# A change to a kernel

A Trainium2 kernel in raw Bass. Each change is traced through the code before it is run; then its result is given, and at the end why.

## The inputs

From the reference program:

~~~python
kernel_name = 'mk_gnn_preln_d1_gnn_r8_93fdd7'
_drawn_inputs = setup_inputs
def setup_inputs(seed: int=0):
    np.random.seed(seed)
    _w = jnp.asarray
    def _rec_inputs():
        import jax
        import jax.numpy as jnp
        _gk = jax.random.key(seed)
        x = -0.000202 + 1 * jax.random.normal(jax.random.fold_in(_gk, 1), (6250, 128), jnp.float32)
        _s = jax.random.randint(jax.random.fold_in(_gk, 2), (100000,), 0, 6250, jnp.int32)
        _d = jax.random.randint(jax.random.fold_in(_gk, 3), (100000,), 0, 6250, jnp.int32)
        _loop = jnp.arange(6250, dtype=jnp.int32)
        src = jnp.concatenate([_s, _d, _loop])
        dst = jnp.concatenate([_d, _s, _loop])
        _o = jnp.argsort(dst, stable=True)
        src = src[_o]
        dst = dst[_o]
        edge_type_3 = jax.random.randint(jax.random.fold_in(_gk, 12), (206250,), 0, 3, jnp.int32)
        node_type_3 = jax.random.randint(jax.random.fold_in(_gk, 13), (6250,), 0, 3, jnp.int32)
        return (x, src, dst, edge_type_3, node_type_3)
    x, src, dst, edge_type_3, node_type_3 = _rec_inputs()
    def _L0_gnn_setup():
        import jax, jax.numpy as jnp
        import numpy as np
        N_NODES = 6250
        N_EDGES = 100000
        D = 128
        T = 3
        NODE_IN = D + T * D
        key = jax.random.key(seed)
        ks = jax.random.split(key, 8)
        scale = 0.05
        return {'node_feature': jax.random.normal(ks[0], (N_NODES, D), jnp.float32), 'W_e': jax.random.normal(ks[1], (T, D, D), jnp.float32) * scale, 'b_e': jnp.zeros((T, D), jnp.float32), 'W_n': jax.random.normal(ks[2], (T, D, NODE_IN), jnp.float32) * scale, 'b_n': jnp.zeros((T, D), jnp.float32), 'edge_src': jax.random.randint(ks[3], (N_EDGES,), 0, N_NODES, jnp.int32), 'edge_dst': jax.random.randint(ks[4], (N_EDGES,), 0, N_NODES, jnp.int32), 'edge_type': jax.random.randint(ks[5], (N_EDGES,), 0, T, jnp.int32), 'node_type': jax.random.randint(ks[6], (N_NODES,), 0, T, jnp.int32)}
    _L0_gnn_all = _L0_gnn_setup()
    _L0_gnn_in = {k: v for k, v in _L0_gnn_all.items() if k in ('W_e', 'b_e', 'W_n', 'b_n')}
    del _L0_gnn_all
    return {'x': x, 'src': src, 'dst': dst, 'edge_type_3': edge_type_3, 'node_type_3': node_type_3, 'L0_gnn_W_e': _L0_gnn_in['W_e'], 'L0_gnn_b_e': _L0_gnn_in['b_e'], 'L0_gnn_W_n': _L0_gnn_in['W_n'], 'L0_gnn_b_n': _L0_gnn_in['b_n']}
def setup_inputs(seed=0):
    import zlib
    import numpy as np
    out = dict(_drawn_inputs(seed))
    spreads = {'L0_gnn_b_e': (0.0, 0.1), 'L0_gnn_b_n': (0.0, 0.1)}
    factors = {}
    for name, (base, spread) in spreads.items():
        noise = np.random.default_rng([zlib.crc32(name.encode()), seed]).standard_normal(out[name].shape)
        drawn = base * np.exp(spread * noise) if base else spread * noise
        out[name] = jnp.asarray(drawn.astype(out[name].dtype))
    for name, factor in factors.items():
        out[name] = (out[name] * factor).astype(out[name].dtype)
    return out
~~~

## The kernel

This version passes the check below. Parts that the changes do not touch are left out, as marked.

~~~python
import concourse.bass as bass
from concourse import mybir
from contextlib import ExitStack
F32 = mybir.dt.float32
I32 = mybir.dt.int32
BF16 = mybir.dt.bfloat16
F16 = mybir.dt.float16
ALU = mybir.AluOpType
ACT = mybir.ActivationFunctionType
AX_X = mybir.AxisListType.X
P = 128
T = 3
EPS = 1e-5
TPG = 4
GE = TPG * P
UN = 4
HN = 8
CHUNKS = (8, 24)
DEVIATE = (7, 18)
FAR = 1 << 20
PAD_SRC = 2666666
PAD_TYPE = -T * PAD_SRC
BATCHES = 22
BW = 2
WT = 15
WE = WT * P
SLOTS = 6
OFF = (0, 3, 9, 11)
WID = (8, 8, 7, 9)
WS = 9
MID = 9
WG = 20
D_OFF = (0, 4, 8, 12, 16, 20, 24, 29, 32, 35, 39, 43, 47, 51, 55)
D_WID = (9, 9, 8, 8, 8, 7, 7, 6, 7, 8, 8, 8, 8, 8, 9)
D_WS = 9
D_MID = 29
D_AT = 7
SL = 64
CUT = (0, 10, 20, 29, 39, 47, 55, 64)
UNITS = ((0, 1), (2, 3), (4, 5, 6))
OWN = ((0, 1, 2, 3), (5, 6, 7, 8), (10, 11, 12, 13, 14))
CROSS = (4, 9)
BG = BW * len(UNITS)
HALF = 64
LEFT = 32
HB = 49
HOTS = 3
WIDE = 8
WAKE = 10
MC = 7
SLOPE = 15.5
SLACK = 64
AHEAD = 72
def build(nc, x, src, dst, etype, ntype, w_e, b_e, w_n, b_n, out):
    N, D = x.shape
    E = src.shape[0]
    NB = -(-N // P)
    NF = N // P
    NR = N - NF * P
    NR16 = NR // 16 * 16
    G = -(-E // GE)
    GF = E // GE
    ER = E - GF * GE
    TD = T * D
    NW = BATCHES * BW
    E0 = E - NW * WE
    GD = -(-E0 // GE)
    NS = GD
    SF = E0 // GE
    SR = E0 - SF * GE
    PIECES = len(CUT) - 1
    NQ = T * BATCHES
    NA = LEFT + NB * P + SL
    NP = D // P + T
    SB_ = 2
    GB = SB_ + 1
    ES = SB_ * GE
    WC = (WT + 1) // 2
    EW = ES + WC * P
    JT = HB * D_WS
    COUNT = (P, GD - P)
    assert D == P and NR and ER and GF == G - 1 and NB == MC * 7 and NB == HB
    assert SF == GD - 1 and SR and NW <= HALF and BW * SL <= 128 and max(D_WID) == D_WS and WT % 2 == 1
    assert HB * max(z - a for a, z in zip(CUT, CUT[1:])) <= 512 and CUT[-1] == SL
    assert 5 * EW <= T * NA and EW % 4 == 0 and OFF[-1] + WS == WG and D_OFF[-1] + D_WS == SL and T * JT < 2048
    assert LEFT >= D_MID and SLOPE * G * 1.0 <= N and P < GD <= 2 * P
    table = nc.dram_tensor("message_table", [NB * P, TD], F32, kind="Internal").ap()
    table_rows = table.rearrange("n (t d) -> (n t) d", t=T)
    kept_planes = nc.dram_tensor("kept_planes", [(T - 1) * MC, P, MC * 3 * D], BF16, kind="Internal").ap()
    own_hT = nc.dram_tensor("own_hT", [NB, D, P], F32, kind="Internal").ap()
    D0, D1 = 1, NS - 4
    def group_at(s):
        return NS - 1 - s
    DENSE = [("build", k) for k in range(BG)]
    for q in range(1, NQ):
# ... lines 96 to 99 left out
    EARLY = BG
    SIZE = {"prod": 3, "finish": 9}
    BUILD_SIZE = (2, 2, 3)
    def size(piece):
        kind, i = piece
        return BUILD_SIZE[i % 3] if kind == "build" else SIZE[kind]
    def dealt(finishing):
        steps = range(D0, D1 + 1)
# ... lines 108 to 110 left out
        for s in steps:
            room += share - SIZE["finish"] * finishing.count(s)
            z = at
            while z < len(DENSE) and (room >= size(DENSE[z]) / 2 or s == D1):
                room -= size(DENSE[z])
                z += 1
            hand[s], at = DENSE[at:z], z
        return hand
    def touches(g, i):
        return SLOPE * g - SLACK - MID <= (i + 1) * P - 1 and SLOPE * g + AHEAD + WG > i * P
    def wide_touches(w, i):
        first = SLOPE / TPG * (E0 // P + w * WT)
        return first - SLACK - D_MID <= (i + 1) * P - 1 and first + AHEAD + SL > i * P
    def plan(hand):
        at = {i: s for s in range(D0, D1 + 1) for kind, i in hand[s] if kind == "prod"}
        last = [at[q * MC + MC - 1] for q in range(NQ)]
        wide_done = [last[NQ - BATCHES + w // BW] + 2 for w in range(NW)]
        ready = [max([s for s in range(NS) if touches(group_at(s), i)] + [wide_done[w] for w in range(NW) if wide_touches(w, i)])
                 for i in range(NB)]
        order = sorted(range(NB), key=lambda i: (ready[i], i))
        fin = []
        for i in order:
            apart = 1 if fin and fin[-1] > last[NQ - 2] + 2 else 2
            fin.append(max(ready[i] + 1, fin[-1] + apart if fin else 0))
        return at, last, ready, order, fin
    HAND = dealt([])
    for _ in range(6):
        HAND = dealt([f + 1 for f in plan(HAND)[4]])
    PROD_STEP, LAST, READY, ORDER, FIN = plan(HAND)
    def pieces(s):
        return HAND.get(s, [])
    LATE = [j for j in range(NB) if FIN[j] > LAST[NQ - 2] + 2]
    SECOND = LATE[1::2]
    def bank_last(j):
        return max([k for k in range(j) if (k in SECOND) == (j in SECOND)], default=None)
    STEPS = FIN[-1] + 3
    ADD_S, ADD_D, THROUGH = [], [], []
# ... lines 148 to 157 left out
    def sums_of(s):
        return [q for q in range(NQ) if LAST[q] + 1 == s]
    def turns_of(s):
        return [q for q in range(NQ) if LAST[q] + 1 == s]
    def adds_of(s):
        return [q for q in range(NQ) if LAST[q] + 2 == s]
    def fin_at(s):
        return [j for j in range(NB) if FIN[j] == s]
    SPLIT = (-1, -1, -1, 0, 0, 0, 2)
    def splits_at(s):
        return [m for m in range(MC) if SPLIT[m] == s]
    def kept_step(k):
        t, c = divmod(k, MC)
        a, z = (PROD_STEP[t * BATCHES * MC] if t else SPLIT[-1]) + 5, PROD_STEP[((t + 1) * BATCHES - 2) * MC]
        return a + (z - 6 - a) * c // (MC - 1)
    KEEP = [kept_step(k) for k in range((T - 1) * MC)]
    FETCH = [PROD_STEP[((k // MC + 1) * BATCHES - 1) * MC + k % MC] for k in range((T - 1) * MC)]
    def keeps_at(s):
        return [k for k in range((T - 1) * MC) if KEEP[k] == s]
    def fetches_at(s):
        return [k for k in range((T - 1) * MC) if FETCH[k] == s]
    with ExitStack() as ctx:
        def sb(name, shape, dt=F32):
            return ctx.enter_context(nc.sbuf_tensor(name, shape, dt))
        def sem(name):
            return ctx.enter_context(nc.semaphore(name))
# ... lines 184 to 189 left out
        def prep(a, k):
            return a[:, k * EW:(k + 1) * EW]
        def near(a):
            return a[:, 0:ES].rearrange("p (b j) -> p b j", b=SB_)
        def far(a):
            return a[:, ES:EW]
        e_src, e_dst, e_typ = (prep(flat, k).bitcast(I32) for k in range(3))
# ... lines 197 to 199 left out
        FW = EW - ES
# ... lines 201 to 203 left out
        AB = HB * BW * SL
        KEPT = [u for own in OWN for u in own]
        JW = HB * sum(D_WID[u] for u in KEPT)
        JAT = {u: HB * sum(D_WID[v] for v in KEPT if v < u) for u in KEPT}
        JB = max(AB, NB * D)
# ... lines 209 to 212 left out
        xb = arena[:, 0:NB * D]
# ... lines 214 to 224 left out
        bound = sb("bound", [P, GB])
# ... lines 226 to 232 left out
        col_d = sb("col_d", [1, BATCHES, 4], I32)
# ... lines 234 to 241 left out
        e_aux = spare[:, 7 * TD + 3 * P:7 * TD + 5 * P].bitcast(I32)
# ... lines 243 to 273 left out
        ps = [ctx.enter_context(nc.psum_tensor(f"ps{i}", [P, 512], F32)) for i in range(8)]
        psT = ps[0:2]
        psH = [ps[2], ps[3], ps[6], ps[7]]
        psE = ps[4:6]
# ... lines 278 to 282 left out
        def sums_bank(j):
            return psQ[(NQ - 2) % 2] if j in SECOND else psF
        edges_in = sem("edges_in")
        x_in = [sem(f"x_in{i}") for i in range(3)]
# ... lines 287 to 297 left out
        xpad = sem("xpad")
# ... lines 299 to 369 left out
        fb_one = arena[:, TD:TD + TPG * TD].rearrange("p (u w) -> p u w", u=TPG)
        fb_key = [arena[:, 5 * TD + k * TPG:5 * TD + (k + 1) * TPG] for k in range(2)]
        fb_raw = arena[:, 5 * TD + 4 * TPG:5 * TD + 7 * TPG].bitcast(I32).rearrange("p (a u) -> p a u", a=3)
        fb_idx = arena[:, 5 * TD + 3 * TPG:5 * TD + 4 * TPG].bitcast(I32)
        fb_stage = arena[:, 6 * TD:7 * TD].rearrange("p (t d) -> p t d", t=T)
        ROWS_OUT = [16 * len(range(s, NB, UN)) for s in range(UN)]
        SETS = "AAAAAADDDADADDA"
        IDX, LOW, KEY, PAIR, OK, TYP = 4, 6, 7, 9, 13, 14
        TURN_AT = (22, 24, 26, 28, 30, 32, 34, 36, 41, 42, 44, 45, 46)
        SHARED = 35
        ZEROES = -(-(T * NA - 5 * EW) // GE)
        EDGE_LOADS = 3 * 6 + 2
        CUTS = (0,) + CHUNKS + (NB,)
        def blk(i):
            return slice(i * D, (i + 1) * D)
        def act_has(i):
            return i % 2 == 0 or i < SHARED
        def wide_keys(to, m):
            n = 2 * TPG
            b = (m - PAIR) // 2
            return (to[:, :, b * n:(b + 1) * n].rearrange("p w (c h) -> p c h w", h=2),
                    psE[m % 2][:, :].rearrange("p (c h w) -> p c h w", h=2, w=HALF)[:, :, :, 0:NW])
        def bank_of(i, p):
            return i // 3 * PIECES + p
        def set_sem(m):
            e = SETS[m]
            return turn_a if e == "A" else turn_d, SETS[:m + 1].count(e)
        block = ctx.enter_context(nc.Block())
        @block.sync
        def _(sp):
            for c in range(3):
                a, b = CUTS[c], min(CUTS[c + 1], NF)
                sp.dma_start(xb[:, a * D:b * D],
                             x[a * P:b * P, :].rearrange("(b p) d -> p b d", p=P)).then_inc(x_in[c], 16)
            sp.wait_ge(xpad, 1)
            sp.dma_start(xb[0:NR16, NF * D:NB * D], x[NF * P:NF * P + NR16, :]).then_inc(x_in[2], 16)
            sp.dma_start(xb[NR16:NR, NF * D:NB * D], x[NF * P + NR16:N, :]).then_inc(x_in[2], 16)
            def load_edges(k):
                wide = [e0[E0:E].rearrange("(w x) -> w x", x=WE) for e0 in (dst, src, etype)]
                if k >= 18:
                    h = (k - 18) * HALF
                    sp.dma_start(e_aux[h:h + NW, :].rearrange("w (a j) -> w a j", a=2),
                                 wide[0].rearrange("w (u j) -> w u j", j=P)[:, 0:D_AT + 1:D_AT, :]).then_inc(edges_in, 16)
                    return
                a, b = k // 6, k % 6
                to, e0 = ((e_dst, dst), (e_src, src), (e_typ, etype))[a]
                pairs = wide[a][:, 0:(WT - 1) * P].rearrange("w (c h j) -> w c h j", h=2, j=P)
                here = far(to).rearrange("p (c j) -> p c j", j=P)
                if b == 0:
                    sp.dma_start(near(to)[0:P, 0, :], e0[0:P * GE]
                                 .rearrange("(r j) -> r j", j=GE)).then_inc(edges_in, 16)
                elif b == 1:
                    sp.dma_start(near(to)[0:SF - P, 1, :], e0[P * GE:SF * GE]
                                 .rearrange("(r j) -> r j", j=GE)).then_inc(edges_in, 16)
                elif b == 2:
                    sp.dma_start(near(to)[SF - P:GD - P, 1, 0:SR], e0[SF * GE:E0]
                                 .rearrange("(r j) -> r j", r=1)).then_inc(edges_in, 16)
                elif b < 5:
                    h = b - 3
                    sp.dma_start(here[h * HALF:h * HALF + NW, 0:WC - 1, :], pairs[:, :, h, :]).then_inc(edges_in, 16)
                else:
                    sp.dma_start(here[0:NW, WC - 1, :], wide[a][:, (WT - 1) * P:WE]).then_inc(edges_in, 16)
            sp.wait_ge(pads, 3)
            for i in range(NB):
                sp.wait_ge(hT_ok, i + 1)
                sp.dma_start(own_hT[i, :, :], hT[:, i % HN, :]).then_inc(hT_out[i % HN], 16)
                sp.wait_ge(tab_msg[i % UN], i // UN + 1)
                sp.dma_start(table[i * P:(i + 1) * P, :], msg[:, i % UN, :]).then_inc(tab_out[i % UN], 16)
                for k in range(i, min(i + 1, EDGE_LOADS)):
                    load_edges(k)
            for s in range(HN):
                sp.wait_ge(hT_out[s], 16 * len(range(s, NB, HN)))
            for s in range(UN):
                sp.wait_ge(tab_out[s], ROWS_OUT[s])
            def load_planes(m):
                if m >= 3:
                    sp.wait_ge(m_low, m - 2)
                sp.dma_start(st[m % 3][:, :, :], table[m * MC * P:(m + 1) * MC * P, 0:D]
                             .rearrange("(h p) d -> p h d", p=P)).then_inc(m_in[m % 3], 16)
            def load_raw(k):
                t, c = k // MC + 1, k % MC
                if k == 0:
                    sp.wait_ge(m_low, MC)
                else:
                    sp.wait_ge(k_low, k)
                sp.dma_start(raw[:, :, :], table[c * MC * P:(c + 1) * MC * P, t * D:(t + 1) * D]
                             .rearrange("(h p) d -> p h d", p=P)).then_inc(k_in, 16)
            def keep(k):
                sp.wait_ge(k_low, k + 1)
                sp.dma_start(kept_planes[k, :, :], made.rearrange("p h v d -> p (h v d)")).then_inc(k_out, 16)
            def fetch(k):
                t, c = k // MC + 1, k % MC
                sp.wait_ge(k_out, 16 * (k + 1))
                sp.wait_ge(d_prod, (t * BATCHES - 1) * MC + c + 1)
                sp.dma_start(planes[:, c * MC:(c + 1) * MC, :, :].rearrange("p h v d -> p (h v d)"),
                             kept_planes[k, :, :]).then_inc(plane_in[c], 16)
            def load_x(j):
                i = ORDER[j]
                if j >= 4:
                    sp.wait_ge(o_st[j % 4], 16 * (j // 4))
                n = min(P, N - i * P)
                sp.dma_start(xr[0:n, j % 4, :], x[i * P:i * P + n, :]).then_inc(x_ld[j % 4], 16)
                sp.dma_start(hT_own[:, j % 4, :], own_hT[i, :, :]).then_inc(hT_ld[j % 4], 16)
            def store(j):
                i = ORDER[j]
                sp.wait_ge(fin_ok, j + 1)
                n = min(P, N - i * P)
                sp.dma_start(out[i * P:i * P + n, :], xr[0:n, j % 4, :]).then_inc(o_st[j % 4], 16)
            for m in splits_at(-1):
# ... lines 479 to 499 left out
        def _(pool):
            pool.iota(iota_p, [[1, P]], base=0, channel_multiplier=0,
                      allow_small_or_imprecise_dtypes=True).then_inc(consts, 1)
            pool.iota(iota_c[:, :], [[0, 1]], base=0, channel_multiplier=1,
                      allow_small_or_imprecise_dtypes=True).then_inc(consts, 1)
            pool.memset(xb[:, NF * D:NB * D], 0.0).then_inc(xpad, 1)
            pool.memset(e_src[:, GE:EW], PAD_SRC).then_inc(pads, 1)
            pool.memset(e_typ[:, GE:EW], PAD_TYPE).then_inc(pads, 1)
            pool.memset(e_aux, FAR)
            pool.memset(e_dst[:, GE:EW], FAR).then_inc(pads, 1)
            pool.iota(bound[:, 0:SB_], [[4 * P, SB_]], base=0, channel_multiplier=4,
                      allow_small_or_imprecise_dtypes=True).then_inc(consts, 1)
            pool.iota(bound[:, SB_:GB], [[0, 1]], base=E0 // P, channel_multiplier=WT,
                      allow_small_or_imprecise_dtypes=True).then_inc(consts, 1)
            pool.iota(iota_j[:, :], [[1, HB * D_WS]], base=1, channel_multiplier=0,
                      allow_small_or_imprecise_dtypes=True).then_inc(consts, 1)
            pool.iota(iota_l[:, :], [[1, P]], base=1, channel_multiplier=0,
                      allow_small_or_imprecise_dtypes=True).then_inc(consts, 1)
            for k in range(ZEROES):
                pool.wait_ge(h_ok, CHUNKS[0] + k + 1)
                a = 5 * EW + k * GE
                pool.memset(flat[:, a:min(a + GE, T * NA)], 0.0).then_inc(acc_zero, 1)
            for done, array in enumerate((1, 0, 3, 2, 4)):
                pool.wait_ge(edge_done, done + 1)
                for k in range(4):
                    a = array * EW + k * EW // 4
                    pool.memset(flat[:, a:a + EW // 4], 0.0).then_inc(acc_zero, 1)
            pool.wait_ge(turn_a, IDX + SB_)
            for s in range(UN):
                pool.wait_ge(tab_out[s], ROWS_OUT[s])
            for s in range(NS):
                if s >= SLOTS:
                    pool.wait_ge(grp_mm, s - (SLOTS - 1))
                for u in range(TPG):
                    pool.indirect_dma_start(
                        out=rows[:, s % SLOTS, u, :], out_offset=None, in_=table_rows,
                        in_offset=bass.IndirectOffsetOnAxis(ap=idx[:, group_at(s), u:u + 1], axis=0),
                    ).then_inc(landed[s % SLOTS], 16)
            pool.wait_ge(ctl_ok, 1)
            rest = pool.value_load(flag[0:1, 0:1], min_val=0, max_val=1)
            with pool.If(rest > 0):
                pool.wait_ge(d_prod, NQ * MC)
                pool.wait_ge(grp_mm, NS)
                pool.wait_ge(d_build, NQ * BW * PIECES)
                pool.iota(fb_iw, [[1, TD]], base=1, channel_multiplier=0,
                          allow_small_or_imprecise_dtypes=True).then_inc(fb_iota, 1)
                turns = pool.alloc_register("turns")
                pool.reg_mov(turns, 1)
                with pool.Fori(0, G) as r:
                    pool.wait_ge(fb_go, pool.snap(turns, min_val=1))
                    pool.reg_add(turns, turns, 1)
                    for u in range(TPG):
                        pool.indirect_dma_start(
                            out=rows[:, 0, u, :], out_offset=None, in_=table_rows,
                            in_offset=bass.IndirectOffsetOnAxis(ap=fb_idx[:, u:u + 1], axis=0),
                        ).then_inc(fb_land, 16)
        @block.tensor
        def _(pe):
            n = [0]
            def weight(a):
                if n[0] >= 2:
                    pe.wait_ge(w_c, n[0] - 1)
                pe.transpose(psT[n[0] % 2][:, 0:P], a, ident[:, :]).then_inc(w_t, 1)
                n[0] += 1
# ... lines 564 to 570 left out
            def tr(i):
                pe.wait_ge(h_ok, i + 1)
                pe.transpose(psT[i % 2][:, 0:P], h[:, i % UN, :], ident[:, :]).then_inc(h_t, 1)
            def mm(i):
# ... lines 575 to 577 left out
                if i == 0:
                    pe.wait_ge(hT_ok, 1)
                    pe.matmul(psH[s][:, 0:TD], hT[:, i % HN, :], weT[:, :], start=True, stop=False)
                    pe.wait_ge(bias_ok, 1)
                    pe.matmul(psH[s][:, 0:TD], ones[:, :], be_all[:, :], start=False, stop=True).then_inc(tab_mm, 1)
                    return
                pe.matmul(psH[s][:, 0:TD], ones[:, :], be_all[:, :], start=True, stop=False)
                pe.wait_ge(hT_ok, i + 1)
                pe.matmul(psH[s][:, 0:TD], hT[:, i % HN, :], weT[:, :], start=False, stop=True).then_inc(tab_mm, 1)
            def turn(m, n, cols):
                if m >= 2:
                    pe.wait_ge(*set_sem(m - 2))
                for u in range(n):
                    t = pe.transpose(psE[m % 2][:, u * P:(u + 1) * P], cols(u), ident[:, :])
                t.then_inc(turn_t, 1)
            def row(m, n, col):
                pe.wait_ge(*set_sem(m - 2))
                for b in range(n):
                    t = pe.matmul(psE[m % 2][0:1, b * P:(b + 1) * P], col(b), ident[:, :], start=True, stop=True)
                t.then_inc(turn_t, 1)
            def part(u):
                return slice(u * P, (u + 1) * P)
# ... lines 600 to 635 left out
            def gathered(s):
                pe.wait_ge(landed[s % SLOTS], 16 * TPG * (s // SLOTS + 1))
                pe.wait_ge(hot_ok, s + 1)
                if s >= 1:
                    pe.wait_ge(acc_add, ADD_S[s - 1])
                to = psS[:, 0:T * WG].rearrange("p (t w) -> p t w", t=T)
                for u in range(TPG):
                    m = pe.matmul(to[:, :, OFF[u]:OFF[u] + WS], rows[:, s % SLOTS, u, :],
                                  onehot[:, s % 4, u, :].rearrange("p (t w) -> p t w", t=T),
                                  start=(u == 0), stop=(u == TPG - 1), skip_group_check=True)
                m.then_inc(grp_mm, 1)
            def hots(i, u):
                if u in CROSS:
                    return lmid[u][:, i // 3 % 2, :], jmid[u][:, i // 3 % 2, :]
                return lhot[:, KEPT.index(u), :], jhot[:, JAT[u]:JAT[u] + HB * D_WID[u]]
# ... lines 651 to 665 left out
            def product(i):
                q, c = divmod(i, MC)
                if c == 0:
                    pe.wait_ge(d_count, BW * PIECES * (q + 1))
                    if q >= 2:
                        pe.wait_ge(acc_add, ADD_D[q - 2])
# ... lines 672 to 680 left out
            def turn_slots(q):
                pe.wait_ge(d_sum, q + 1)
                pe.transpose(psQ[q % 2][:, 3 * D:3 * D + BW * SL], slots[:, q % 2, :],
                             ident[0:BW * SL, 0:BW * SL]).then_inc(d_turn, 1)
            def finish(j):
                i = ORDER[j]
# ... lines 687 to 742 left out
        def _(act):
# ... lines 744 to 747 left out
            act.wait_ge(zeroed, 1)
            act.dma_start(nt_raw[0:NF, :], ntype[0:NF * P].rearrange("(b p) -> b p", p=P)).then_inc(small_in, 16)
            act.dma_start(nt_raw[NF:NB, 0:NR], ntype[NF * P:N].rearrange("(b p) -> b p", b=1)).then_inc(small_in, 16)
            n = [0]
            def weight(o, a):
                act.wait_ge(w_t, n[0] + 1)
                act.copy(o, psT[n[0] % 2][:, 0:a]).then_inc(w_c, 1)
                n[0] += 1
            def deviations(c):
                a, b = CUTS[c], CUTS[c + 1]
                act.wait_ge(var_ok, c + 1)
                act.activation(std[:, a:b], mv[:, a:b, 1], ACT.Sqrt, bias=eps[:, 0:1]).then_inc(std_ok, 1)
            def norm(i):
                act.activation(h[:, i % UN, :], xb[:, blk(i)], ACT.Relu, scale=rstd[:, i:i + 1],
                               bias=nbias[:, i:i + 1]).then_inc(h_ok, 1)
            def copy_t(i):
                act.wait_ge(h_t, i + 1)
                if i >= HN:
                    act.wait_ge(tab_mm, i - HN + 1)
                    act.wait_ge(hT_out[i % HN], 16 * (i // HN))
                act.copy(hT[:, i % HN, :], psT[i % 2][:, 0:P]).then_inc(hT_ok, 1)
            def relu(i):
                act.wait_ge(tab_mm, i + 1)
                if i >= UN:
                    act.wait_ge(tab_out[i % UN], 16 * (i // UN))
                act.activation(msg[:, i % UN, :], psH[i % UN][:, 0:TD], ACT.Relu).then_inc(tab_msg[i % UN], 1)
            def take(m):
                act.wait_ge(turn_t, m + 1)
                if m < IDX:
                    act.copy(wnT[:, m, :], psE[m % 2][:, 0:TD]).then_inc(turn_a, 1)
                    return
                if m < LOW:
                    b = m - IDX
                    act.copy(idx[:, b * P:b * P + COUNT[b], :].rearrange("p g u -> p u g"),
                             psE[m % 2][:, :].rearrange("p (u g) -> p u g", u=TPG)[:, :, 0:COUNT[b]]).then_inc(turn_a, 1)
                    return
                act.copy(*wide_keys(jkey, m)).then_inc(turn_a, 1)
# ... lines 785 to 791 left out
            for i in range(NB):
                if i + 1 < NB:
                    if i + 1 in DEVIATE:
                        deviations(DEVIATE.index(i + 1) + 1)
                    if i + 1 in CHUNKS:
                        act.wait_ge(norm_ok, CHUNKS.index(i + 1) + 2)
                    norm(i + 1)
                copy_t(i)
# ... lines 800 to 804 left out
            act.wait_ge(turn_t, TYP + 1)
            act.copy(ntT[:, :], psE[TYP % 2][:, 0:NB]).then_inc(turn_a, 1)
            def counted(i):
                q, k = divmod(i, BG)
                if k == 0 and q >= 2:
                    act.wait_ge(d_prod, (q - 1) * MC)
                for p in UNITS[i % 3]:
                    m, n = bank_of(i, p), CUT[p + 1] - CUT[p]
                    a = k // 3 * SL + CUT[p]
                    act.wait_ge(d_build, m + 1)
                    act.copy(counts[q % 2][:, :, a:a + n],
                             psB[m % 3][:, 0:HB * n].rearrange("p (w h) -> p h w", w=n)).then_inc(d_count, 1)
            def plane_top(m):
                act.wait_ge(m_in[m % 3], 16 * (m // 3 + 1))
                act.copy(planes[:, m * MC:(m + 1) * MC, 0, :], st[m % 3][:, :, :]).then_inc(m_top, 1)
            def plane_mid(m):
                act.wait_ge(m_rest, m + 1)
                act.copy(planes[:, m * MC:(m + 1) * MC, 1, :], st[m % 3][:, :, :]).then_inc(m_mid, 1)
            def kept_top(k):
                act.wait_ge(k_in, 16 * (k + 1))
                if k == 0:
                    act.wait_ge(m_low, MC)
                else:
                    act.wait_ge(k_out, 16 * k)
                act.copy(made[:, :, 0, :], raw[:, :, :]).then_inc(k_top, 1)
            def kept_mid(k):
                act.wait_ge(k_rest, k + 1)
                act.copy(made[:, :, 1, :], raw[:, :, :]).then_inc(k_mid, 1)
# ... lines 833 to 876 left out
                def again(i, n, at):
                    act.wait_ge(fb_row, i + 1)
                    act.dma_start(xr[0:n, 0, :], x[at, :]).then_inc(fb_x, 16)
                    act.wait_ge(fb_x, i * 16 + 16)
                    act.activation(fb_h_own, xr[:, 0, :], ACT.Relu, scale=rstd[:, bass.ds(i, 1)],
                                   bias=nbias[:, bass.ds(i, 1)]).then_inc(fb_h, 1)
                    act.copy(fb_stage[:, :, :], nodes[:, :, bass.ds(i * P, P)])
                    act.wait_ge(fb_t, i + 1)
                    act.copy(fb_hT_own, psF[:, TD:TD + P]).then_inc(fb_hT, 1)
                    act.wait_ge(fb_row, i + 2)
                    act.dma_start(out[at, :], xr[0:n, 0, :]).then_inc(fb_out, 16)
                    act.wait_ge(fb_out, i * 16 + 16)
# ... lines 889 to 892 left out
        def _(dve):
            c = [0]
            def link(ins):
                c[0] += 1
                ins.then_inc(dv, 1)
                dve.wait_ge(dv, c[0])
# ... lines 899 to 920 left out
            link(dve.tensor_tensor(bound[:, SB_:GB], bound[:, SB_:GB], upper[:, :], ALU.subtract))
            def three_rows(b, to):
                part, top = bias_p, bias_h
                left = bias[b]
                for k in range(2):
                    link(dve.tensor_copy(top[:, k, :], left))
                    link(dve.scalar_tensor_tensor(out=part[:, k, :], in0=top[:, k, :], scalar=pick[:, k:k + 1], in1=left,
                                                  op0=ALU.mult, op1=ALU.add))
                    left = part[:, k, :]
                return dve.tensor_copy(to, left)
            def sums(i):
                dve.bn_stats(stats[:, i % 4, :], xb[:, blk(i)]).then_inc(stat, 1)
            def moments(i):
                dve.wait_ge(stat, i + 1)
                return dve.bn_aggr(mv[:, i, :], stats[:, i % 4, :])
            def chunk_stats(a, b, whole=True):
                sums(a)
                for i in range(a, b):
                    if i + 1 < b:
                        sums(i + 1)
                    m = moments(i)
                if whole:
                    m.then_inc(var_ok, 1)
            def inverses(k):
                a, b = CUTS[k], CUTS[k + 1]
                dve.wait_ge(std_ok, k + 1)
                link(dve.reciprocal(rstd[:, a:b], std[:, a:b]))
                dve.scalar_tensor_tensor(out=nbias[:, a:b], in0=mv[:, a:b, 0], scalar=-1.0, in1=rstd[:, a:b],
                                         op0=ALU.mult, op1=ALU.mult).then_inc(norm_ok, 1)
            def relu(i):
                dve.wait_ge(tab_mm, i + 1)
                if i >= UN:
                    dve.wait_ge(tab_out[i % UN], 16 * (i // UN))
                dve.tensor_scalar(msg[:, i % UN, :], psH[i % UN][:, 0:TD], 0.0, None, ALU.max).then_inc(tab_msg[i % UN], 1)
            dve.wait_ge(x_in[0], 16)
            chunk_stats(CUTS[0], CUTS[1])
            inverses(0)
            dve.wait_ge(bias_in, 32)
            three_rows(0, be_all[0:3, :]).then_inc(bias_ok, 1)
            dve.wait_ge(x_in[1], 16)
            chunk_stats(CUTS[1], CUTS[2])
            dve.wait_ge(x_in[2], 48)
            half = (CUTS[2] + CUTS[3]) // 2
            chunk_stats(CUTS[2], half, False)
            inverses(1)
            chunk_stats(half, CUTS[3])
            def parts(a, u):
                return near(a)[:, :, u * P:(u + 1) * P]
            def tile(a, u):
                return far(a)[:, u * P:(u + 1) * P]
            def level(a):
                return a[:, 0:SB_].unsqueeze(2)
            dve.wait_ge(edges_in, 16 * EDGE_LOADS)
            dve.wait_ge(consts, 6)
            dve.wait_ge(windows, 1)
            dve.scalar_tensor_tensor(out=e_idx, in0=near(e_src), scalar=float(T), in1=near(e_typ),
                                     op0=ALU.mult, op1=ALU.add).then_inc(idx_ok, 1)
            dve.tensor_reduce(mid[:, 0:SB_], parts(e_dst, 2), AX_X, ALU.min)
            dve.tensor_reduce(mid[:, SB_:GB], e_aux[:, P:2 * P], AX_X, ALU.min)
            dve.tensor_reduce(lo[:, 0:SB_], near(e_dst), AX_X, ALU.min)
            link(dve.tensor_reduce(lo[:, SB_:GB], e_aux[:, 0:P], AX_X, ALU.min))
            inverses(2)
            dve.scalar_tensor_tensor(out=lo[:, 0:SB_], in0=mid[:, 0:SB_], scalar=float(MID), in1=lo[:, 0:SB_],
                                     op0=ALU.subtract, op1=ALU.min)
            link(dve.scalar_tensor_tensor(out=lo[:, SB_:GB], in0=mid[:, SB_:GB], scalar=float(D_MID), in1=lo[:, SB_:GB],
                                          op0=ALU.subtract, op1=ALU.min))
            dve.sem_inc(low_ok, 1)
            link(dve.tensor_scalar(bound[:, :], bound[:, :], SLOPE / 4, float(SLACK), ALU.mult, ALU.subtract))
            link(dve.tensor_tensor(mid[:, :], lo[:, :], bound[:, :], ALU.subtract))
            link(dve.tensor_scalar(mid[:, :], mid[:, :], float(SLACK + AHEAD), float(FAR), ALU.is_gt, ALU.mult))
            link(dve.tensor_tensor(bound[:, :], bound[:, :], mid[:, :], ALU.add))
            for u in range(TPG):
                dve.scalar_tensor_tensor(out=parts(e_rel, u), in0=parts(e_dst, u), scalar=float(OFF[u]),
                                         in1=level(lo).to_broadcast([P, SB_, P]),
                                         op0=ALU.subtract, op1=ALU.subtract)
            for u in range(WC):
                dve.scalar_tensor_tensor(out=tile(e_rel, u), in0=tile(e_dst, u), scalar=off_v[:, u:u + 1],
                                         in1=lo[:, SB_:GB].to_broadcast([P, P]), op0=ALU.subtract, op1=ALU.subtract)
            dve.tensor_tensor(near(e_key), near(e_dst), level(bound).to_broadcast([P, SB_, GE]), ALU.is_ge)
            link(dve.tensor_tensor(far(e_key), far(e_dst), bound[:, SB_:GB].to_broadcast([P, FW]), ALU.is_ge))
            dve.sem_inc(edge_done, 1)
            link(dve.scalar_tensor_tensor(out=e_ok, in0=e_rel, scalar=0.0, in1=e_key, op0=ALU.is_ge, op1=ALU.mult))
# ... lines 1003 to 1029 left out
            def hot(s):
                if s >= 4:
                    dve.wait_ge(grp_mm, s - 3)
                dve.tensor_tensor(onehot[:, s % 4, :, :], iota_b, key[:, group_at(s), :].unsqueeze(2).to_broadcast(shape),
                                  ALU.is_equal).then_inc(hot_ok, 1)
            def dense_hot(i):
                q, k = divmod(i, BG)
                t, b = divmod(q, BATCHES)
                w, kind = b * BW + k // 3, k % 3
                if i >= 3:
                    dve.wait_ge(d_build, bank_of(i - 3, UNITS[kind][-1]) + 1)
                def column_hot(to, u):
                    dve.tensor_scalar(to, iota_j[:, 0:HB * D_WID[u]], float(t * JT), jkey[:, w, u:u + 1],
                                      ALU.add, ALU.is_equal)
                numbers = iota_l[:, :] if i < 2 else iota_n
                for u in OWN[kind]:
                    column_hot(jhot[:, JAT[u]:JAT[u] + HB * D_WID[u]], u)
                if kind < 2:
                    u = CROSS[kind]
# ... lines 1049 to 1052 left out
                at = KEPT.index(u)
                full = [P, n, P]
                dve.tensor_tensor(lhot[:, at:at + n, :], numbers.unsqueeze(1).to_broadcast(full),
                                  lkey[:, w, u:u + n].unsqueeze(2).to_broadcast(full),
                                  ALU.is_equal).then_inc(dhot_ok, 1)
            def taken(m, to, n):
                dve.wait_ge(turn_t, m + 1)
                return to.rearrange("p g u -> p u g"), psE[m % 2][:, :].rearrange("p (u g) -> p u g", u=TPG)[:, :, 0:n]
            def take_low():
                dve.wait_ge(turn_t, LOW + 1)
                got = psE[LOW % 2]
                dve.tensor_scalar(col_s[:, 0:GD], got[0:1, 0:GD], float(LEFT), None, ALU.add)
                dve.tensor_scalar(col_d[:, :, 0:BW], got[0:1, SB_ * P:SB_ * P + NW].rearrange("p (b k) -> p b k", k=BW),
                                  float(LEFT), None, ALU.add).then_inc(turn_d, 1)
            def take_key(b):
                dve.tensor_copy(*taken(KEY + b, key[:, b * P:b * P + COUNT[b], :], COUNT[b])).then_inc(turn_d, 1)
            def take_low_bits(b):
                m = PAIR + 2 * b + 1
                dve.wait_ge(turn_t, m + 1)
                to, got = wide_keys(lkey, m)
                dve.tensor_scalar(to, got, 1.0, None, ALU.add).then_inc(turn_d, 1)
            relu(SHARED)
            link(dve.scalar_tensor_tensor(out=e_ok, in0=e_typ, scalar=0.0, in1=e_ok, op0=ALU.is_lt, op1=ALU.max))
            dve.sem_inc(edge_done, 1)
            relu(SHARED + 2)
            link(dve.tensor_reduce(all_ok[:, :], e_ok, AX_X, ALU.min))
            dve.sem_inc(ok_all, 1)
            dve.sem_inc(edge_done, 1)
# ... lines 1081 to 1108 left out
            def at_col(reg, width):
                return bass.ds(dve.snap(reg, min_val=0, max_val=NA - width), width)
            def add_to(there, sums_, count):
                if count > 1:
                    dve.wait_ge(acc_add, count - 1)
                dve.tensor_tensor(there, sums_, there, ALU.add).then_inc(acc_add, 1)
            def add(s):
                g = group_at(s)
                if s == 0 or g % 4 == 3:
                    dve.load(cols, col_s[0:1, g - g % 4:g - g % 4 + 4])
                dve.wait_ge(grp_mm, s + 1)
                add_to(acc[:, :, at_col(cols[g % 4], WG)], psS[:, 0:T * WG].rearrange("p (t w) -> p t w", t=T), ADD_S[s])
            def dense_add(q):
                t, b = divmod(q, BATCHES)
                dve.load(dense_cols, col_d[0:1, b, :])
                dve.wait_ge(d_turn, q + 1)
                for k in range(BW):
                    add_to(acc[:, t, at_col(dense_cols[k], SL)], psQ[q % 2][:, 3 * D + k * SL:3 * D + (k + 1) * SL],
                           ADD_D[q] - BW + k + 1)
            def dense_sum(q):
                dve.wait_ge(d_prod, (q + 1) * MC)
                if q >= 2:
                    dve.wait_ge(d_turn, q - 1)
                dve.tensor_reduce(slots[:, q % 2, :], psQ[q % 2][0:BW * SL, 0:3 * D].rearrange("p (v d) -> p d v", v=3),
                                  AX_X, ALU.add).then_inc(d_sum, 1)
            def plane_rest(m):
                dve.wait_ge(m_top, m + 1)
                dve.tensor_tensor(st[m % 3][:, :, :], st[m % 3][:, :, :], planes[:, m * MC:(m + 1) * MC, 0, :],
                                  ALU.subtract).then_inc(m_rest, 1)
            def plane_low(m):
                dve.wait_ge(m_mid, m + 1)
                dve.tensor_tensor(planes[:, m * MC:(m + 1) * MC, 2, :], st[m % 3][:, :, :],
                                  planes[:, m * MC:(m + 1) * MC, 1, :], ALU.subtract).then_inc(m_low, 1)
            def kept_rest(k):
                dve.wait_ge(k_top, k + 1)
                dve.tensor_tensor(raw[:, :, :], raw[:, :, :], made[:, :, 0, :], ALU.subtract).then_inc(k_rest, 1)
            def kept_low(k):
                dve.wait_ge(k_mid, k + 1)
                dve.tensor_tensor(made[:, :, 2, :], raw[:, :, :], made[:, :, 1, :], ALU.subtract).then_inc(k_low, 1)
            def finish(j):
                i = ORDER[j]
                dve.wait_ge(x_ld[j % 4], 16 * (j // 4 + 1))
                dve.wait_ge(fin_mm, j + 1)
                for t in range(T):
                    if t:
                        dve.wait_ge(fin_part, (T - 1) * j + t)
                    dve.scalar_tensor_tensor(out=xr[:, j % 4, :], in0=sums_bank(j)[:, t * D:(t + 1) * D], scalar=mask[:, t, i:i + 1],
                                             in1=xr[:, j % 4, :], op0=ALU.mult, op1=ALU.add).then_inc(
                                                 fin_part if t < T - 1 else fin_ok, 1)
# ... lines 1158 to 1202 left out
            with dve.If(rest > 0):
# ... lines 1204 to 1207 left out
                def rest_group(r):
# ... lines 1209 to 1217 left out
                    with dve.Fori(0, NB) as k:
                        dve.tensor_tensor(fb_one, fb_iw.unsqueeze(1).to_broadcast(wide),
                                          fb_key[0].unsqueeze(2).to_broadcast(wide), ALU.is_equal).then_inc(fb_hot, 1)
                        dve.wait_ge(fb_hot, r * NB + (k + 1))
                        dve.tensor_scalar(fb_key[1], fb_key[0], float(TD), None, ALU.subtract)
# ... lines 1223 to 1240 left out
                with dve.Fori(0, NB) as i:
                    dve.wait_ge(fb_h, i + 1)
                    dve.wait_ge(fb_fin, i + 1)
                    for t in range(T):
                        if t:
                            dve.wait_ge(fb_part, i * (T - 1) + t)
                        dve.scalar_tensor_tensor(out=xr[:, 0, :], in0=psF[:, t * D:(t + 1) * D],
                                                 scalar=mask[:, t, bass.ds(i, 1)], in1=xr[:, 0, :],
                                                 op0=ALU.mult, op1=ALU.add).then_inc(fb_part if t < T - 1 else fb_row, 1)
_INS = ["x", "src", "dst", "edge_type_3", "node_type_3", "L0_gnn_W_e", "L0_gnn_b_e", "L0_gnn_W_n", "L0_gnn_b_n"]
def kernel(**inputs):
# ... lines 1252 to 1256 left out
    arrays, args = {}, []
    for name in _INS:
        a = _np.ascontiguousarray(inputs[name])
        arrays[f"in_{name}_dram"] = a
        args.append(nc.dram_tensor(f"in_{name}_dram", a.shape, _mybir.dt.from_np(a.dtype), kind="ExternalInput").ap())
    shape = _np.shape(inputs["x"])
    out = nc.dram_tensor("out_dram", shape, _mybir.dt.float32, kind="ExternalOutput").ap()
# ... lines 1264 to 1267 left out
~~~

## The check

Each version is built for the chip and then run in the instruction-level simulator with its race detector on. The run must end, and the outputs must be finite and agree with the reference within bounds. A version can fail by a data race, a semaphore race, a deadlock, NaN or inf, wrong values, a read of memory that it has not written, or a refusal by the build. The simulator fills memory that was never written with NaN and refuses most reads of bytes that still belong to an earlier tile.

## Change 1, to the kernel above

~~~diff
--- before.py
+++ after.py
@@ -16,7 +16,8 @@
 UN = 4
 HN = 8
 CHUNKS = (8, 24)
-DEVIATE = (7, 18)
+XB = 4
+DEVIATE = (6, 18)
 FAR = 1 << 20
 PAD_SRC = 2666666
 PAD_TYPE = -T * PAD_SRC
@@ -24,6 +25,7 @@
 BW = 2
 WT = 15
 WE = WT * P
+LEAD = 4
 SLOTS = 6
 OFF = (0, 3, 9, 11)
 WID = (8, 8, 7, 9)
@@ -64,6 +66,7 @@
     TD = T * D
     NW = BATCHES * BW
     E0 = E - NW * WE
+    LR = LEAD + NW
     GD = -(-E0 // GE)
     NS = GD
     SF = E0 // GE
@@ -80,7 +83,7 @@
     JT = HB * D_WS
     COUNT = (P, GD - P)
     assert D == P and NR and ER and GF == G - 1 and NB == MC * 7 and NB == HB
-    assert SF == GD - 1 and SR and NW <= HALF and BW * SL <= 128 and max(D_WID) == D_WS and WT % 2 == 1
+    assert SF == GD - 1 and SR and LR <= HALF and LR % 16 == 0 and BW * SL <= 128 and max(D_WID) == D_WS and WT % 2 == 1
     assert HB * max(z - a for a, z in zip(CUT, CUT[1:])) <= 512 and CUT[-1] == SL
     assert 5 * EW <= T * NA and EW % 4 == 0 and OFF[-1] + WS == WG and D_OFF[-1] + D_WS == SL and T * JT < 2048
     assert LEFT >= D_MID and SLOPE * G * 1.0 <= N and P < GD <= 2 * P
@@ -379,7 +382,9 @@
         SHARED = 35
         ZEROES = -(-(T * NA - 5 * EW) // GE)
         EDGE_LOADS = 3 * 6 + 2
+        G16 = (SF - P) // 16 * 16
         CUTS = (0,) + CHUNKS + (NB,)
+        X_PARTS = -(-(NF - CHUNKS[1]) // XB)
         def blk(i):
             return slice(i * D, (i + 1) * D)
         def act_has(i):
@@ -388,7 +393,7 @@
             n = 2 * TPG
             b = (m - PAIR) // 2
             return (to[:, :, b * n:(b + 1) * n].rearrange("p w (c h) -> p c h w", h=2),
-                    psE[m % 2][:, :].rearrange("p (c h w) -> p c h w", h=2, w=HALF)[:, :, :, 0:NW])
+                    psE[m % 2][:, :].rearrange("p (c h w) -> p c h w", h=2, w=HALF)[:, :, :, LEAD:LR])
         def bank_of(i, p):
             return i // 3 * PIECES + p
         def set_sem(m):
@@ -397,46 +402,53 @@
         block = ctx.enter_context(nc.Block())
         @block.sync
         def _(sp):
-            for c in range(3):
-                a, b = CUTS[c], min(CUTS[c + 1], NF)
+            def load_x_rows(a, b, c):
                 sp.dma_start(xb[:, a * D:b * D],
                              x[a * P:b * P, :].rearrange("(b p) d -> p b d", p=P)).then_inc(x_in[c], 16)
-            sp.wait_ge(xpad, 1)
-            sp.dma_start(xb[0:NR16, NF * D:NB * D], x[NF * P:NF * P + NR16, :]).then_inc(x_in[2], 16)
-            sp.dma_start(xb[NR16:NR, NF * D:NB * D], x[NF * P + NR16:N, :]).then_inc(x_in[2], 16)
-            def load_edges(k):
-                wide = [e0[E0:E].rearrange("(w x) -> w x", x=WE) for e0 in (dst, src, etype)]
-                if k >= 18:
-                    h = (k - 18) * HALF
-                    sp.dma_start(e_aux[h:h + NW, :].rearrange("w (a j) -> w a j", a=2),
-                                 wide[0].rearrange("w (u j) -> w u j", j=P)[:, 0:D_AT + 1:D_AT, :]).then_inc(edges_in, 16)
-                    return
-                a, b = k // 6, k % 6
-                to, e0 = ((e_dst, dst), (e_src, src), (e_typ, etype))[a]
-                pairs = wide[a][:, 0:(WT - 1) * P].rearrange("w (c h j) -> w c h j", h=2, j=P)
+            arrays = ((e_src, src), (e_typ, etype), (e_dst, dst))
+            def first_groups(to, e0):
+                sp.dma_start(near(to)[0:P, 0, :], e0[0:P * GE]
+                             .rearrange("(r j) -> r j", j=GE)).then_inc(edges_in, 16)
+            def more_groups(to, e0):
+                sp.dma_start(near(to)[0:G16, 1, :], e0[P * GE:(P + G16) * GE]
+                             .rearrange("(r j) -> r j", j=GE)).then_inc(edges_in, 16)
+            def last_groups(to, e0):
+                sp.dma_start(near(to)[G16:SF - P, 1, :], e0[(P + G16) * GE:SF * GE]
+                             .rearrange("(r j) -> r j", j=GE)).then_inc(edges_in, 16)
+                sp.dma_start(near(to)[SF - P:GD - P, 1, 0:SR], e0[SF * GE:E0]
+                             .rearrange("(r j) -> r j", r=1)).then_inc(edges_in, 16)
+            def dense_tiles(e0):
+                return e0[E0 - LEAD * WE:E].rearrange("(w u j) -> w u j", u=WT, j=P)
+            def dense_rows(to, e0):
                 here = far(to).rearrange("p (c j) -> p c j", j=P)
-                if b == 0:
-                    sp.dma_start(near(to)[0:P, 0, :], e0[0:P * GE]
-                                 .rearrange("(r j) -> r j", j=GE)).then_inc(edges_in, 16)
-                elif b == 1:
-                    sp.dma_start(near(to)[0:SF - P, 1, :], e0[P * GE:SF * GE]
-                                 .rearrange("(r j) -> r j", j=GE)).then_inc(edges_in, 16)
-                elif b == 2:
-                    sp.dma_start(near(to)[SF - P:GD - P, 1, 0:SR], e0[SF * GE:E0]
-                                 .rearrange("(r j) -> r j", r=1)).then_inc(edges_in, 16)
-                elif b < 5:
-                    h = b - 3
-                    sp.dma_start(here[h * HALF:h * HALF + NW, 0:WC - 1, :], pairs[:, :, h, :]).then_inc(edges_in, 16)
-                else:
-                    sp.dma_start(here[0:NW, WC - 1, :], wide[a][:, (WT - 1) * P:WE]).then_inc(edges_in, 16)
+                for h in range(2):
+                    sp.dma_start(here[h * HALF:h * HALF + LR, 0:WC - h, :],
+                                 dense_tiles(e0)[:, h:WT:2, :]).then_inc(edges_in, 16)
+            for c in range(2):
+                load_x_rows(CUTS[c], CUTS[c + 1], c)
+            for a in arrays:
+                first_groups(*a)
             sp.wait_ge(pads, 3)
+            for a in arrays:
+                more_groups(*a)
+                dense_rows(*a)
+            for h in range(2):
+                sp.dma_start(e_aux[h * HALF:h * HALF + LR, :].rearrange("w (a j) -> w a j", a=2),
+                             dense_tiles(dst)[:, 0:D_AT + 1:D_AT, :]).then_inc(edges_in, 16)
+            for a in arrays:
+                last_groups(*a)
             for i in range(NB):
                 sp.wait_ge(hT_ok, i + 1)
                 sp.dma_start(own_hT[i, :, :], hT[:, i % HN, :]).then_inc(hT_out[i % HN], 16)
                 sp.wait_ge(tab_msg[i % UN], i // UN + 1)
                 sp.dma_start(table[i * P:(i + 1) * P, :], msg[:, i % UN, :]).then_inc(tab_out[i % UN], 16)
-                for k in range(i, min(i + 1, EDGE_LOADS)):
-                    load_edges(k)
+                if i < X_PARTS:
+                    a = CHUNKS[1] + i * XB
+                    load_x_rows(a, min(a + XB, NF), 2)
+                if i == X_PARTS:
+                    sp.wait_ge(xpad, 1)
+                    sp.dma_start(xb[0:NR16, NF * D:NB * D], x[NF * P:NF * P + NR16, :]).then_inc(x_in[2], 16)
+                    sp.dma_start(xb[NR16:NR, NF * D:NB * D], x[NF * P + NR16:N, :]).then_inc(x_in[2], 16)
             for s in range(HN):
                 sp.wait_ge(hT_out[s], 16 * len(range(s, NB, HN)))
             for s in range(UN):
@@ -509,7 +521,7 @@
             pool.memset(e_dst[:, GE:EW], FAR).then_inc(pads, 1)
             pool.iota(bound[:, 0:SB_], [[4 * P, SB_]], base=0, channel_multiplier=4,
                       allow_small_or_imprecise_dtypes=True).then_inc(consts, 1)
-            pool.iota(bound[:, SB_:GB], [[0, 1]], base=E0 // P, channel_multiplier=WT,
+            pool.iota(bound[:, SB_:GB], [[0, 1]], base=E0 // P - LEAD * WT, channel_multiplier=WT,
                       allow_small_or_imprecise_dtypes=True).then_inc(consts, 1)
             pool.iota(iota_j[:, :], [[1, HB * D_WS]], base=1, channel_multiplier=0,
                       allow_small_or_imprecise_dtypes=True).then_inc(consts, 1)
@@ -959,11 +971,9 @@
             three_rows(0, be_all[0:3, :]).then_inc(bias_ok, 1)
             dve.wait_ge(x_in[1], 16)
             chunk_stats(CUTS[1], CUTS[2])
-            dve.wait_ge(x_in[2], 48)
-            half = (CUTS[2] + CUTS[3]) // 2
-            chunk_stats(CUTS[2], half, False)
             inverses(1)
-            chunk_stats(half, CUTS[3])
+            dve.wait_ge(x_in[2], 16 * (X_PARTS + 2))
+            chunk_stats(CUTS[2], CUTS[3])
             def parts(a, u):
                 return near(a)[:, :, u * P:(u + 1) * P]
             def tile(a, u):
@@ -1062,7 +1072,7 @@
                 dve.wait_ge(turn_t, LOW + 1)
                 got = psE[LOW % 2]
                 dve.tensor_scalar(col_s[:, 0:GD], got[0:1, 0:GD], float(LEFT), None, ALU.add)
-                dve.tensor_scalar(col_d[:, :, 0:BW], got[0:1, SB_ * P:SB_ * P + NW].rearrange("p (b k) -> p b k", k=BW),
+                dve.tensor_scalar(col_d[:, :, 0:BW], got[0:1, SB_ * P + LEAD:SB_ * P + LR].rearrange("p (b k) -> p b k", k=BW),
                                   float(LEFT), None, ALU.add).then_inc(turn_d, 1)
             def take_key(b):
                 dve.tensor_copy(*taken(KEY + b, key[:, b * P:b * P + COUNT[b], :], COUNT[b])).then_inc(turn_d, 1)
~~~

### Trace

1. The diff in order.
- Constants: XB=4, LEAD=4, LR; DEVIATE[0] goes 7→6. The assert uses LR.
- G16 and X_PARTS are added. `wide_keys` takes columns LEAD:LR of psE.
- SP: x chunk 2 moves into the table loop in parts. Edge loads into `flat` and `e_aux` move ahead of the loop, and dense rows are now LR=48 per half.
- Pool: the base of `bound[:, SB_:GB]` drops by LEAD*WT.
- DVE: the half chunk is removed, `inverses(1)` precedes the `x_in[2]` wait, and the wait value changes.
- DVE: `col_d` reads shifted columns of psE[0].

2. Numbers. E=206250, NW=44, WE=1920, so E0=121770. NB=49, NF=48, NR=106, NR16=96. GD=238, SF=237, SR=426. LR=48, which is ≤64 and divisible by 16, so the assert holds. G16=(237-128)//16*16=96. X_PARTS=ceil(24/4)=6.

3. Near loads. `first_groups` writes rows 0:128 of block 0 from edges 0..65535. `more_groups` writes rows 0:96 of block 1. `last_groups` writes rows 96:109, then row 109 with 426 columns. The slices meet at (128+96)*512 and at 237*512, with no gap or overlap. Columns 426..511 of row 109 and rows 110..127 keep the pad values.

4. Do the first loads race with the pad memsets, as they now precede `sp.wait_ge(pads, 3)`? The memsets cover `[:, GE:EW]`, and block 0 is columns 0:GE, so the ranges are disjoint. Everything in block 1, the far part and `e_aux` is issued after the wait. `pool.memset(e_aux, FAR)` has no increment of its own, but it precedes the `e_dst` memset that gives the third one; the GpSimd queue is FIFO and each core works on its own partitions. An unseen earlier user of block 0 in `flat` cannot be checked from the printed lines. The later zeroes start at 5*EW or wait for `edge_done`.

5. Dense loads. `dense_tiles` begins at 121770-7680=114090. The remainder is 92160=48*1920, so the rearrange is exact. h=0 takes tiles 0,2..14, which is 8 tiles into `0:WC`, with WC=8. h=1 takes tiles 1..13, 7 tiles into `0:7`. The shapes match [48,8,128] and [48,7,128]. The rows are 0:48 and 64:112. The slice for `e_aux` is 0:8:7, tiles 0 and 7, viewed as a=2 by 128 columns, which fits 256 columns.

6. Do windows and rows still agree? Row p holds window p-4. `bound` has base 951-60 plus 15p, giving 951 at p=4, as window 0 had. Rows 64 and up subtract `upper`, written in unseen lines; nothing in the shift changes the distance between the halves. `wide_keys` takes 48-4=44 columns for the NW columns of `jkey` and `lkey`. `col_d` reads 256+4 : 256+48, 44 values, as BATCHES*BW requires. All three consumers move by the same 4.

7. What do rows 0..3 and 64..67 now do? They hold real edges that the gathered groups also own. Their keys are turned into PSUM columns 0..3, which are skipped, so nothing is added twice. They do enter `all_ok`. Their dst values lie on the same sorted slope (about 33 edges a node, 58 nodes a window against SL=64), and their bounds extrapolate with the same multiplier. If one failed its window, the flag would turn on the general path, which recomputes the output; parts of that path are left out. That is a cost, and no printed line makes it wrong.

8. Counts on `edges_in`: each array issues 1+1+2+2=6, so 18, plus 2 for `e_aux`, is 20=EDGE_LOADS. DVE waits for 320, the full total, so sharing the semaphore among DMAs in flight leaves no ambiguity.

9. Counts on `x_in[2]`: parts at i=0..5 cover blocks 24:28 up to 44:48, and i=6 adds the two tail DMAs after `xpad`. The total is 8*16=128, and DVE waits 16*(6+2)=128. `x_in[0]` and `x_in[1]` get 16 each, as waited. The tail split 0:96 and 96:106 is unchanged.

10. Is there a cycle through SP? DVE blocks on x_in[2] until SP passes i=6, which needs hT_ok≥7 and tab_msg[2]≥2. Those come from ACT (6<SHARED) and PE.
- ACT at i=5 runs `deviations(1)`, needing var_ok≥2, given by the second chunk after x_in[1] only.
- At i=7 ACT waits norm_ok≥2. `inverses(1)` gives it, now placed before the x_in[2] wait; it needs std_ok≥2, which ACT issued at i=5.
- bias_ok is given before that too.
- ACT next needs var_ok≥3 at i=17, well past block 6.
- norm_ok≥3 is at i=23 and needs the edges, whose loads are all issued before the loop.
- The printed TURN_AT starts at 22, so nothing before block 6 depends on the turns.
- relu(4) waits for tab_out[0]≥16, which SP issued at i=0.
No cycle is found.

11. Statistics. The third chunk is now whole, so `var_ok` still counts 3. `stat` grows by one per block and `moments(i)` waits i+1. Slot i%4 is refilled by sums(i+4), after moments(i+2) has waited for `stat` ≥ i+3, the increment of sums(i+2), which is issued after moments(i). `inverses(1)` reads mv[:, 8:24] after std_ok, which itself followed the last bn_aggr of that chunk. The xb blocks 24..48 are written before the 128 wait and read after it; norm(24) comes after norm_ok≥3.

12. Does the earlier `e_aux` load meet another tenant of `spare`? Its pad memset already had to survive from before `pads` reaches 3 until the old load, so a tenant written in between would have destroyed the pads of the passing code. Those bytes are free at the new time. The same reasoning covers the `[:, GE:EW]` columns.

13. Weighing. The riskiest new dependence is x chunk 2 behind the table loop; `inverses(1)` ahead of `dve.wait_ge(x_in[2], 16 * (X_PARTS + 2))` closes it. The index shift by LEAD is consistent in loads, bound, keys and columns. What remains is the unseen early use of `flat` and the extra rows in `all_ok`. The forecast is a pass.

Verdict before the run: it passes the check (chance of passing: 87 in 100).

### Result

The version passed the check.

## Why change 1 passed

A near version deadlocked:

~~~text
DeadlockException: Deadlock detected!
simulate(): machine quiescent with 66 timeline(s) still parked — deadlock:
  core 0 I-108: parked on SemWait { wait: SyncWait { sync_type: semaphore, id: 140, ant_name: Some("tab_msg2"), wait_mode: sem_ge_imm, wait_value: Some(2), wait_reg: None }, receive_overhead_ns: 0 }
  core 0 I-14153: parked on SemWait { wait: SyncWait { sync_type: semaphore, id: 122, ant_name: Some("norm_ok"), wait_mode: sem_ge_imm, wait_value: Some(2), wait_reg: None }, receive_overhead_ns: 8 }
[cut]
~~~

From that version to this one:

~~~diff
--- before.py
+++ after.py
@@ -18,5 +18,5 @@
 CHUNKS = (8, 24)
 XB = 4
-DEVIATE = (7, 18)
+DEVIATE = (6, 18)
 FAR = 1 << 20
 PAD_SRC = 2666666
@@ -972,9 +972,7 @@
             dve.wait_ge(x_in[1], 16)
             chunk_stats(CUTS[1], CUTS[2])
+            inverses(1)
             dve.wait_ge(x_in[2], 16 * (X_PARTS + 2))
-            half = (CUTS[2] + CUTS[3]) // 2
-            chunk_stats(CUTS[2], half, False)
-            inverses(1)
-            chunk_stats(half, CUTS[3])
+            chunk_stats(CUTS[2], CUTS[3])
             def parts(a, u):
                 return near(a)[:, :, u * P:(u + 1) * P]
~~~

The riskiest place is the cycle SP, ACT, DVE. The tail of x, the last two increments of `x_in[2]`, is issued at `if i == X_PARTS:`, trip 6. Before it SP waits `tab_msg[i % UN]` for `i // UN + 1`: `tab_msg[2]` ≥ 2, which relu(6) supplies. ACT at i = 7 waits `norm_ok` ≥ 2 before norm(8). DVE gives that second increment in `inverses(1)`. The line that keeps this sound is `inverses(1)` standing ahead of `dve.wait_ge(x_in[2], 16 * (X_PARTS + 2))`. It needs std_ok ≥ 2, and ACT can supply that once var_ok reaches 2, from blocks 8 to 23.

In the near version `inverses(1)` followed that wait. SP had issued six parts, 96 of 128. The message shows one instruction parked on `tab_msg2` ≥ 2, likely SP at trip 6, and one on `norm_ok` ≥ 2, likely ACT at i = 7. DVE's own park is cut from the message; by the code it is the 128 wait. That relu(6) comes after ACT's i = 7 wait rests on left-out lines, but the two parks fit it.

The rule comes from the code and the message: each engine runs its queue in order, so an increment must not stand behind a wait that depends on it. A chip run was not run.

The trace in hindsight. Step 10 decided it, by listing SP's trip 6 needs and placing `inverses(1)` before the 128 wait; it left relu(6)'s place behind ACT's i = 7 wait unstated, which rests on left-out lines. One false phrase there: "given by the second chunk after x_in[1] only". DVE also passes x_in[0] ≥ 16, std_ok ≥ 1 and bias_in ≥ 32 first; none of the printed ones depends on the table loop. Step 7: "turned into PSUM columns 0..3" holds for rows 0..3; rows 64..67 land in columns 64..67 of each 128. Both are skipped. Step 7's view that the extra rows fit their windows is a guess, and the pass does not show which path ran. The doubt on early use of `flat` is settled for the simulator.

To carry over. When loads move into a loop that waits on other engines' results, list what the loop needs up to the last load, and check that the engine waiting for the full load count has already issued every increment those results depend on.
